# Output bias folded into the residual during the token stage, with a single-slot split remainder to pay for the space

A Trainium2 kernel in raw Bass, reviewed for correctness before it was run.

## The reference

~~~python
import numpy as np
import jax
import jax.numpy as jnp
def _softmax(x, axis=-1):
    return jax.nn.softmax(x, axis=axis)
def _gelu(x):
    return jax.nn.gelu(x, approximate=True)
def _silu(x):
    return jax.nn.silu(x)
def _sigmoid(x):
    return jax.nn.sigmoid(x)
def _layernorm(x, axis=-1, eps=1e-05):
    m = jnp.mean(x, axis=axis, keepdims=True)
    v = jnp.var(x, axis=axis, keepdims=True)
    return (x - m) / jnp.sqrt(v + eps)
def _scatter_add(tgt, idx, src, axis=0):
    return tgt.at[idx].add(src)
def _segment_sum(src, seg, n):
    return jax.ops.segment_sum(src, seg, n)
kernel_name = 'mk_recurrent_d1_jaxref_r4_9406a7'
def setup_inputs(seed: int=0):
    np.random.seed(seed)
    _w = jnp.asarray
    def _L0_attn_setup():
        import jax, jax.numpy as jnp
        import numpy as np
        import math
        EMBED_DIM = 256
        NUM_HEADS = 16
        HEAD_DIM = EMBED_DIM // NUM_HEADS
        key = jax.random.key(seed)
        ks = jax.random.split(key, 5)
        B, S, D = (2, 512, EMBED_DIM)
        s = 1.0 / math.sqrt(D)
        x = jax.random.normal(ks[0], (B, S, D), dtype=jnp.float32)
        W_qkv = jax.random.normal(ks[1], (3 * D, D), dtype=jnp.float32) * s
        b_qkv = jax.random.normal(ks[2], (3 * D,), dtype=jnp.float32) * 0.01
        W_out = jax.random.normal(ks[3], (D, D), dtype=jnp.float32) * s
        b_out = jax.random.normal(ks[4], (D,), dtype=jnp.float32) * 0.01
        return {'x': x, 'W_qkv': W_qkv, 'b_qkv': b_qkv, 'W_out': W_out, 'b_out': b_out}
    _L0_attn_in = _L0_attn_setup()
    def _L0_ffn_setup():
        import jax, jax.numpy as jnp
        import numpy as np
        B, S, H = (2, 1024, 256)
        I = 128
        E = 8
        TOPK = 2
        NGROUP = 2
        TOPK_GROUP = 1
        ROUTED_SCALE = 1.0
        def _silu(x):
            return x * jax.nn.sigmoid(x)
        key = jax.random.key(seed)
        ks = jax.random.split(key, 9)
        def w(k, shape, s=0.05):
            return jax.random.normal(k, shape, dtype=jnp.float32) * s
        return {'hidden_states': jax.random.normal(ks[0], (B, S, H), dtype=jnp.float32), 'router_weight': w(ks[1], (E, H)), 'correction_bias': w(ks[2], (E,)), 'w_gate': w(ks[3], (E, H, I)), 'w_up': w(ks[4], (E, H, I)), 'w_down': w(ks[5], (E, I, H)), 'sw_gate': w(ks[6], (H, I)), 'sw_up': w(ks[7], (H, I)), 'sw_down': w(ks[8], (I, H))}
    _L0_ffn_in = _L0_ffn_setup()
    _d = {'L0_attn_x': _L0_attn_in['x'], 'L0_attn_W_qkv': _L0_attn_in['W_qkv'], 'L0_attn_b_qkv': _L0_attn_in['b_qkv'], 'L0_attn_W_out': _L0_attn_in['W_out'], 'L0_attn_b_out': _L0_attn_in['b_out'], 'L0_ffn_router_weight': _L0_ffn_in['router_weight'], 'L0_ffn_correction_bias': _L0_ffn_in['correction_bias'], 'L0_ffn_w_gate': _L0_ffn_in['w_gate'], 'L0_ffn_w_up': _L0_ffn_in['w_up'], 'L0_ffn_w_down': _L0_ffn_in['w_down'], 'L0_ffn_sw_gate': _L0_ffn_in['sw_gate'], 'L0_ffn_sw_up': _L0_ffn_in['sw_up'], 'L0_ffn_sw_down': _L0_ffn_in['sw_down']}
    _x0 = _d['L0_attn_x']
    _d['L0_attn_x'] = jax.random.normal(jax.random.fold_in(jax.random.key(seed), 1), (4, 2048, 256), dtype=_x0.dtype)
    del _x0
    return _d
def reference(L0_attn_x, L0_attn_W_qkv, L0_attn_b_qkv, L0_attn_W_out, L0_attn_b_out, L0_ffn_router_weight, L0_ffn_correction_bias, L0_ffn_w_gate, L0_ffn_w_up, L0_ffn_w_down, L0_ffn_sw_gate, L0_ffn_sw_up, L0_ffn_sw_down):
    def _L0_attn_ref(x, W_qkv, b_qkv, W_out, b_out):
        import jax, jax.numpy as jnp
        import numpy as np
        import math
        EMBED_DIM = 256
        NUM_HEADS = 16
        HEAD_DIM = EMBED_DIM // NUM_HEADS
        B, S, D = x.shape
        H, Hd = (NUM_HEADS, HEAD_DIM)
        slopes = jnp.power(2.0, 8.0 * jnp.arange(0, -H, -1, dtype=jnp.float32) / H)
        qkv = x @ W_qkv.T + b_qkv
        qkv = qkv.reshape(B, S, 3, H, Hd).transpose(2, 0, 3, 1, 4)
        q, k, v = (qkv[0], qkv[1], qkv[2])
        scores = jnp.einsum('bhqd,bhkd->bhqk', q, k) / math.sqrt(Hd)
        pos = jnp.arange(S)
        rel = jnp.abs(pos[None, :] - pos[:, None]).astype(jnp.float32)
        bias = -slopes[:, None, None] * rel
        probs = jax.nn.softmax(scores + bias[None], axis=-1)
        out = jnp.einsum('bhqk,bhkd->bhqd', probs, v)
        out = out.transpose(0, 2, 1, 3).reshape(B, S, D)
        return out @ W_out.T + b_out
    def _L0_ffn_ref(hidden_states, router_weight, correction_bias, w_gate, w_up, w_down, sw_gate, sw_up, sw_down):
        import jax, jax.numpy as jnp
        import numpy as np
        B, S, H = (2, 1024, 256)
        I = 128
        E = 8
        TOPK = 2
        NGROUP = 2
        TOPK_GROUP = 1
        ROUTED_SCALE = 1.0
        def _silu(x):
            return x * jax.nn.sigmoid(x)
        b, s, h = hidden_states.shape
        x = hidden_states.reshape(-1, h)
        logits = x @ router_weight.T
        scores = jax.nn.sigmoid(logits)
        scores_for_choice = scores + correction_bias[None, :]
        e_per_g = E // NGROUP
        group_scores = jax.lax.top_k(scores_for_choice.reshape(-1, NGROUP, e_per_g), 2)[0].sum(-1)
        group_idx = jax.lax.top_k(group_scores, TOPK_GROUP)[1]
        group_mask = jax.nn.one_hot(group_idx, NGROUP, dtype=scores.dtype).sum(1)
        score_mask = jnp.repeat(group_mask, e_per_g, axis=1)
        masked = jnp.where(score_mask > 0, scores_for_choice, 0.0)
        topk_idx = jax.lax.top_k(masked, TOPK)[1]
        topk_w = jnp.take_along_axis(scores, topk_idx, axis=1)
        topk_w = topk_w / (topk_w.sum(-1, keepdims=True) + 1e-20)
        topk_w = topk_w * ROUTED_SCALE
        comb = (jax.nn.one_hot(topk_idx, E, dtype=x.dtype) * topk_w[..., None]).sum(1)
        g = jnp.einsum('th,ehi->tei', x, w_gate)
        u = jnp.einsum('th,ehi->tei', x, w_up)
        y = jnp.einsum('tei,eih->teh', _silu(g) * u, w_down)
        routed = jnp.einsum('teh,te->th', y, comb).reshape(b, s, h)
        shared = _silu(hidden_states @ sw_gate) * (hidden_states @ sw_up) @ sw_down
        return routed + shared
    x = L0_attn_x
    xn = _layernorm(x, axis=-1)
    s = _L0_attn_ref(xn, L0_attn_W_qkv, L0_attn_b_qkv, L0_attn_W_out, L0_attn_b_out)
    g = _silu(_L0_ffn_ref(xn, L0_ffn_router_weight, L0_ffn_correction_bias, L0_ffn_w_gate, L0_ffn_w_up, L0_ffn_w_down, L0_ffn_sw_gate, L0_ffn_sw_up, L0_ffn_sw_down))
    x = x + s * g
    return x
_drawn_inputs = setup_inputs
def setup_inputs(seed=0):
    import zlib
    import numpy as np
    out = dict(_drawn_inputs(seed))
    spreads = {}
    factors = {'L0_attn_b_qkv': 35.608,
     'L0_attn_b_out': 44.359,
     'L0_ffn_correction_bias': 14.972,
     'L0_ffn_router_weight': 3.602}
    for name, (base, spread) in spreads.items():
        noise = np.random.default_rng([zlib.crc32(name.encode()), seed]).standard_normal(out[name].shape)
        drawn = base * np.exp(spread * noise) if base else spread * noise
        out[name] = jnp.asarray(drawn.astype(out[name].dtype))
    for name, factor in factors.items():
        out[name] = (out[name] * factor).astype(out[name].dtype)
    return out
~~~

## The kernel before

This version passed the check below.

Parts that the change does not touch are left out, as marked.

~~~python
from contextlib import ExitStack
import numpy as np
import concourse.bass as bass
from concourse import mybir
ALU = mybir.AluOpType
ACT = mybir.ActivationFunctionType
AX = mybir.AxisListType
RMAX = bass.bass_isa.ReduceOp.max
F32 = mybir.dt.float32
BF16 = mybir.dt.bfloat16
F16 = mybir.dt.float16
U16 = mybir.dt.uint16
I32 = mybir.dt.int32
P = 128
B, S, D = 4, 2048, 256
H, HD = 16, 16
E, I = 8, 128
NE = E + 1
BH = B * H
DC = D // P
TB = 512
NBLK = B * S // TB
BPB = S // TB
TT = TB // P
KT = S // P
PAIRS = 6
RB = 12
RC = 3
RS = 13
R0 = RS + RC
ROWS = R0 + PAIRS * HD
DEPTH = 4
TILES = 2 * KT
RING = 3
XS = 2.0 ** 11
VW = 32
EXPERTS = (E, *range(E))
LIFT = 32.0
LEAST_RECIP, MOST_RECIP = 2.0 ** -100, 2.0 ** 48
QUARTER_AT, EXTREMES_AT, DIVIDE_AT = (3, 4, 5, 6), 7, 14
TURN_K_AT = 13
# ... lines 42 to 62 left out
def constants():
# ... lines 64 to 82 left out
    return {
# ... lines 84 to 86 left out
        "slopes": np.tile(slope[None], (P, 1)),
# ... lines 88 to 90 left out
        "lower": np.tile(low.reshape(1, E, E), (P, 1, 1)),
        "ident": np.eye(P, dtype=np.float32),
    }
class Room:
    def __init__(self, nc, ctx, tag, keep):
        self.nc, self.ctx, self.tag, self.whole = nc, ctx, tag, keep["whole"]
    def sb(self, name, shape, dt=F32):
        return self.ctx.enter_context(self.nc.sbuf_tensor(f"{name}_{self.tag}", shape, dt))
    def ps(self, name, shape, dt=F32):
        return self.ctx.enter_context(self.nc.psum_tensor(f"{name}_{self.tag}", shape, dt))
    def sem(self, name):
        return self.whole.enter_context(self.nc.semaphore(f"{name}_{self.tag}"))
class Steps:
    def __init__(self, engine, sem, per):
        self.engine, self.sem, self.per = engine, sem, per
    def begin(self, turn):
        self.turn, self.k = turn, 0
    def __call__(self, ins):
        self.k += 1
        ins.then_inc(self.sem, 1)
        self.engine.wait_ge(self.sem, self.turn * self.per + self.k)
    def end(self):
        assert self.k == self.per, (self.k, self.per)
def tokens_stage(nc, a, keep):
    x_all, gate_all = keep["x_all"], keep["gate_all"]
    with ExitStack() as ctx:
        r = Room(nc, ctx, "tok", keep)
# ... lines 118 to 122 left out
        w_gu = r.sb("w_gu", [P, 2, DC, 2, NE, I], F16)
        flat = gate_all[:].rearrange("p t d -> p (t d)")
        at_gu = NBLK * TT * D // 2
        at_qkv = at_gu + 2 * DC * NE * I
        at_r = at_qkv + DC * 3 * D
# ... lines 128 to 130 left out
        flat_gu = lambda c: flat[:, at_gu + 2 * c * NE * I:at_gu + 2 * (c + 1) * NE * I]
        size_gu = lambda c: flat[:, 2048 + 2 * c * NE * I:2048 + 2 * (c + 1) * NE * I]
        size_qkv, size_r = flat[:, 0:DC * 3 * D], flat[:, DC * 3 * D:DC * (3 * D + E)]
        peak = r.sb("peak", [P, 4])
        power = r.sb("power", [P, 4])
        scale = r.sb("scale", [P, 3])
        undo = r.sb("undo", [P, 3])
        undo_q = r.sb("undo_q", [P, 1])
        w_d = r.sb("w_d", [P, NE, D])
        b_qk = r.sb("b_qk", [P, 2 * DC])
        b_v = r.sb("b_v", [P, D])
        b_c = r.sb("b_c", [P, E])
        x = r.sb("x", [P, TT, D])
        v_block = r.sb("v_block", [P, H, TT, HD])
        xT = r.sb("xT", [P, 2, 2, DC, TB], F16)
        stats = r.sb("stats", [P, TT, 6])
        mv = r.sb("mv", [P, TT, 2])
        var = r.sb("var", [P, TT])
        std = r.sb("std", [P, TT])
        rstd = r.sb("rstd", [P, TT])
        qk = r.sb("qk", [P, 2 * DC, TB])
        rest = r.sb("rest", [P, 2, TB])
        parts = r.sb("parts", [P, 2, 3, TB], BF16)
        shift = r.sb("shift", [H, 3, TB], BF16)
        hid = r.sb("hid", [P, 2, TB])
        score = r.sb("score", [P, TT, E])
        choice = r.sb("choice", [P, TT, E])
        pair = r.sb("pair", [P, TT * 2, 6])
        group = r.sb("group", [P, TT * 2])
        gmask = r.sb("gmask", [P, TT, 2])
        beat = r.sb("beat", [P, TT, E, E])
        tie = r.sb("tie", [P, TT, E, E])
        rank = r.sb("rank", [P, TT, E])
        comb = r.sb("comb", [P, TT, E])
# ... lines 165 to 167 left out
        T = r.ps("T", [P, DC, TB])
        GU = r.ps("GU", [P, 4, TB])
        Y = r.ps("Y", [P, 2, TB])
        PRODUCTS = [(c, w, x) for c in range(DC) for w, x in ((0, 0), (0, 1), (1, 0))]
        ORDER = (2, 3, 0, 1)
        SPLIT_AT = {1: 1, 2: 2, 4: 3}
        OWN_AT, STATS_AT, NORM_AT, SHIFT_AT, TURN_AT = 4, 3, 5, 6, 7
        loaded = r.sem("loaded")
        x_in = r.sem("x_in")
        var_ready = r.sem("var_ready")
# ... lines 178 to 198 left out
        rest_ready = r.sem("rest_ready")
        part2 = r.sem("part2")
        part3 = r.sem("part3")
        parts_out = [r.sem(f"parts_out{n}") for n in range(2)]
        sig = r.sem("sig")
        own_ready = r.sem("own_ready")
        own_read = r.sem("own_read")
        shift_ready = r.sem("shift_ready")
        shift_out = r.sem("shift_out")
        gu_mm = r.sem("gu_mm")
        silu = r.sem("silu")
        hid_ready = r.sem("hid_ready")
        down_mm = r.sem("down_mm")
        added = r.sem("added")
        gate_out = r.sem("gate_out")
        dve_step = r.sem("dve_step")
        ln_step = r.sem("ln_step")
        wT = a["wT_qkv"].rearrange("(c p) n -> p c n", p=P)
        first_loads = [(ident[:], a["ident"]), (raw_qkv, wT), (raw_r, a["wT_router"].rearrange("(c p) n -> p c n", p=P))]
        gu_loads = []
        for c in range(DC):
            rows = slice(c * P, (c + 1) * P)
            for n, (w, sw) in enumerate((("w_gate", "sw_gate"), ("w_up", "sw_up"))):
                gu_loads += [(raw_gu[:, c, n, 0:E, :], a[w][:, rows, :].rearrange("e p i -> p e i")),
                             (raw_gu[:, c, n, E, :], a[sw][rows, :])]
        loads = [
            (b_qk[:], a["b_qkv"].rearrange("(c p) -> p c", p=P)[:, 0:2 * DC]),
            (b_v[:], a["b_qkv"].rearrange("(o n) -> o n", o=1)[:, 2 * D:3 * D].broadcast_to([P, D])),
            (b_c[:], a["correction_bias"].rearrange("(o n) -> o n", o=1).broadcast_to([P, E])),
            (head_of[:], a["head_of"]), (lower[:], a["lower"]),
            (w_d[:, 0:E, :], a["w_down"].rearrange("e i h -> i e h")),
            (w_d[:, E, :], a["sw_down"]),
        ]
        ALL_LOADED = 16 * len(loads)
        x_rows = a["x"].rearrange("b s d -> (b s) d")
        q_parts = keep["q_parts"].rearrange("(n p d) s -> n p d s", p=3, d=HD)
        k_parts = keep["k_parts"].rearrange("(n p d) s -> n p d s", p=3, d=HD)
        v_rows = keep["values"].rearrange("(n p) k -> p n k", p=P)
        shifts = keep["shifts"].rearrange("(n p) s -> n p s", p=RC)
        with nc.Block() as block:
            @block.sync
            def _(sp):
                def load_x(j):
                    sp.dma_start(x_all[:, bass.ds(j * TT, TT), :], x_rows[bass.ds(j * TB, TB), :].rearrange("(t p) d -> p t d", p=P)).then_inc(x_in, 16)
                def store_parts(b, g):
                    j = b * BPB + g
                    for k, m in enumerate(ORDER):
                        dst = (q_parts if m < DC else k_parts)[bass.ds(b * H + 8 * (m % DC), 8), :, :, g * TB:(g + 1) * TB]
                        sp.wait_ge(part1, 4 * j + k + 1)
                        sp.wait_ge(part2, 4 * j + k + 1)
                        sp.wait_ge(part3, 4 * j + k + 1)
                        for n in range(3):
                            sp.dma_start(dst[:, n], parts[:, k % 2, n, :]).then_inc(parts_out[k % 2], 16)
                        if k == 0:
                            sp.wait_ge(v_out, j + 2)
                            sp.dma_start(v_rows[:, bass.ds(b * H, H), g * TT * HD:(g + 1) * TT * HD],
                                         v_block[:].rearrange("p h t d -> p h (t d)")).then_inc(v_stored, 16)
                    sp.wait_ge(shift_ready, j + 1)
                    for n in range(3):
                        sp.dma_start(shifts[bass.ds(b * H, H), n, g * TB:(g + 1) * TB], shift[:, n, :]).then_inc(shift_out, 16)
                load_x(0)
                with nc.allow_non_contiguous_dma(reason="512 biases, once"):
                    for group, sem in ((first_loads, raw_in), (gu_loads[:4], raw_gu_in[0]), (gu_loads[4:], raw_gu_in[1]), (loads, loaded)):
                        for dst, src in group:
                            sp.dma_start(dst, src).then_inc(sem, 16)
# ... lines 264 to 273 left out
                for n in range(2):
                    sp.wait_ge(parts_out[n], 16 + 96 * NBLK)
                sp.wait_ge(shift_out, 16 + 48 * NBLK)
                sp.wait_ge(v_stored, 16 + 16 * NBLK)
            @block.tensor
            def _(pe):
# ... lines 280 to 317 left out
                def body(j, par, last):
# ... lines 319 to 323 left out
                    mm.then_inc(v_mm, 1)
                    pe.wait_ge(gate_out, j + 1)
                    for t in range(TT):
                        for k, (c, w, x) in enumerate(PRODUCTS):
# ... lines 328 to 331 left out
                    pe.wait_ge(w_low, 2 + DC)
                    pe.wait_ge(loaded, ALL_LOADED)
                    gate_up(j, par, 0)
                    for e in range(1, NE):
# ... lines 336 to 339 left out
                        if e == OWN_AT:
                            pe.wait_ge(own_ready, j + 1)
                            pe.wait_ge(v_out, j + 2)
                            for c in range(DC):
                                mm = pe.matmul(T[0:H, 0, :], head_of[:, c, :], qk[:, DC + c, :], start=(c == 0), stop=(c == DC - 1))
                            mm.then_inc(own_mm, 1)
                    if not last:
# ... lines 347 to 351 left out
                pe.wait_ge(w_low, 2)
                k_chunks(0, 0)
                with pe.Fori(0, NBLK // 2 - 1) as i:
                    body(2 * i, 0, False)
                    body(2 * i + 1, 1, False)
                body(NBLK - 2, 0, False)
                body(NBLK - 1, 1, True)
            @block.gpsimd
            def _(pool):
                for n, (lo, hi) in enumerate(((0, 2), (2, 3))):
                    pool.wait_ge(peaked, n + 1)
                    nc.gpsimd.partition_all_reduce(power[:, lo:hi], peak[:, lo:hi], P, RMAX).then_inc(topped, 1)
                with pool.Fori(0, NBLK) as j:
                    for k, m in enumerate(ORDER):
                        pool.wait_ge(part1, 4 * j + k + 1)
                        pool.wait_ge(qk_out, 4 * j + k + 1)
                        nc.gpsimd.tensor_tensor(rest[:, k % 2, :], qk[:, m, :], parts[:, k % 2, 0, :],
                                                ALU.subtract).then_inc(rest_ready, 1)
                        pool.wait_ge(part2, 4 * j + k + 1)
                        pool.wait_ge(rest_ready, 4 * j + k + 1)
                        nc.gpsimd.tensor_tensor(parts[:, k % 2, 2, :], rest[:, k % 2, :], parts[:, k % 2, 1, :],
                                                ALU.subtract).then_inc(part3, 1)
            @block.scalar
            def _(act):
                def high(n, dst, src):
                    nc.scalar.activation(dst, src, ACT.Copy, scale=scale[:, n:n + 1]).then_inc(w_high, 1)
                def size(dst, src):
                    nc.scalar.activation(dst, src, ACT.Abs).then_inc(sized, 1)
                def root():
                    return nc.scalar.activation(std[:], var[:], ACT.Sqrt)
                def split(j, k):
                    act.wait_ge(qk_out, 4 * j + k + 1)
                    act.wait_ge(parts_out[k % 2], 96 * j + 48 * (k // 2) + 16)
                    nc.scalar.copy(parts[:, k % 2, 0, :], qk[:, ORDER[k], :]).then_inc(part1, 1)
                    act.wait_ge(rest_ready, 4 * j + k + 1)
                    nc.scalar.copy(parts[:, k % 2, 1, :], rest[:, k % 2, :]).then_inc(part2, 1)
                def sum_of(j):
                    return gate_all[:, bass.ds(j * TT, TT), :].rearrange("p t d -> p (t d)")
                def take_xT(j, par):
                    act.wait_ge(turned, j + 1)
                    for c in range(DC):
                        nc.scalar.activation(xT[:, par, 0, c, :], T[:, c, :], ACT.Copy, scale=XS).then_inc(xT_high, 1)
                def body(j, par, last):
                    split(j, 0)
                    for e in range(NE):
                        act.wait_ge(gu_mm, NE * j + e + 1)
                        act.wait_ge(down_mm, NE * j + max(e - 1, 0) + 1)
                        nc.scalar.activation(hid[:, e % 2, :], GU[:, 2 * (e % 2), :], ACT.Silu,
# ... lines 400 to 404 left out
                        if e == 1:
                            act.wait_ge(down_mm, NE * j + 1 + 1)
                            nc.scalar.copy(sum_of(j), Y[:].rearrange("p a n -> p (a n)")).then_inc(added, 1)
                        if e in SPLIT_AT:
                            split(j, SPLIT_AT[e])
                        if e == TURN_AT and not last:
                            take_xT(j + 1, 1 - par)
# ... lines 412 to 414 left out
                    act.wait_ge(added, NE * (j + 1))
                    nc.scalar.activation(sum_of(j), sum_of(j), ACT.Silu).then_inc(gate_out, 1)
                act.sem_inc(parts_out[0], 16)
                act.sem_inc(parts_out[1], 16)
# ... lines 419 to 432 left out
                for c in range(DC):
                    high(2, w_gu[:, 0, c].rearrange("p w e i -> p (w e i)"), flat_gu(c))
                with act.Fori(0, NBLK // 2 - 1) as i:
                    body(2 * i, 0, False)
                    body(2 * i + 1, 1, False)
                body(NBLK - 2, 0, False)
                body(NBLK - 1, 1, True)
            @block.vector
            def _(dve):
                v = nc.vector
                step = Steps(dve, dve_step, 17)
                ln = Steps(dve, ln_step, 3)
                once = Steps(dve, r.sem("dve_once"), 10)
                once.begin(0)
                def peaks(n, sizes, count):
                    dve.wait_ge(sized, count)
                    return v.tensor_reduce(peak[:, n:n + 1], sizes, AX.X, ALU.max)
                def scales(lo, hi, n):
                    dve.wait_ge(topped, n + 1)
                    top, mask = power[:, lo:hi], 0x7F800000
                    once(v.tensor_scalar(top, top, 2.0 ** -96, None, ALU.max))
                    once(v.tensor_scalar(top.bitcast(I32), top.bitcast(I32), mask, None, ALU.bitwise_and))
                    v.tensor_scalar(undo[:, lo:hi], top, 2.0 ** -14 / XS, None, ALU.mult)
                    once(v.reciprocal(scale[:, lo:hi], top))
                    once(v.tensor_scalar(scale[:, lo:hi], scale[:, lo:hi], 2.0 ** 14, None, ALU.mult))
                    v.tensor_scalar(undo_q[:], undo[:, 0:1], HD ** -0.5, None, ALU.mult).then_inc(scaled, 1)
                def low_part(n, w, raw):
                    dve.wait_ge(w_high, n + 1)
                    v.scalar_tensor_tensor(out=w[:, 1], in0=raw, scalar=scale[:, n:n + 1], in1=w[:, 0],
                                           op0=ALU.mult, op1=ALU.subtract).then_inc(w_low, 1)
                def tile_of(j, t):
                    return x_all[:, bass.ds(j * TT + t, 1), :].rearrange("p o d -> p (o d)")
                def ln_stats(j):
                    ln.begin(j)
                    dve.wait_ge(x_in, 16 * (j + 1))
                    for t in range(TT):
# ... lines 469 to 473 left out
                    ln(last)
                    v.tensor_scalar(var[:], mv[:, :, 1], 1e-5, None, ALU.add).then_inc(var_ready, 1)
                def ln_apply(j):
                    dve.wait_ge(std_ready, j + 1)
                    ln(v.reciprocal(rstd[:], std[:]))
                    for t in range(TT):
                        ins = v.tensor_scalar(x[:, t, :], tile_of(j, t), mv[:, t, 0:1], rstd[:, t:t + 1], ALU.subtract, ALU.mult)
                    ins.then_inc(xn_ready, 1)
                    ln.end()
# ... lines 483 to 519 left out
                def shifts_of(j):
                    own = qk[0:H, DC, :]
                    dve.wait_ge(own_mm, j + 2)
                    v.tensor_scalar(own, T[0:H, 0, :], -1.0, -LIFT, ALU.mult, ALU.add).then_inc(own_read, 1)
                    dve.wait_ge(own_read, j + 2)
                    dve.wait_ge(shift_out, 48 * j + 16)
# ... lines 526 to 535 left out
                def body(j, par, last):
                    step.begin(j)
                    for k, m in enumerate(ORDER):
# ... lines 539 to 541 left out
                        v.tensor_scalar(qk[:, m, :], GU[:, m, :], undo_q[:] if m < DC else undo[:, 0:1], b_qk[:, m:m + 1],
                                        ALU.mult, ALU.add).then_inc(qk_out, 1)
                    dve.wait_ge(v_mm, j + 1)
                    dve.wait_ge(v_stored, 16 * j + 16)
# ... lines 546 to 550 left out
                    for e in range(NE):
                        dve.wait_ge(silu, NE * j + e + 1)
                        v.scalar_tensor_tensor(out=hid[:, e % 2, :], in0=GU[:, 2 * (e % 2) + 1, :], scalar=undo[:, 2:3],
                                               in1=hid[:, e % 2, :], op0=ALU.mult, op1=ALU.mult).then_inc(hid_ready, 1)
                        if e == 0:
                            rivals(j)
# ... lines 557 to 574 left out
                    weigh(j, NE - 1)
                    step.end()
                dve.sem_inc(v_out, 1)
                dve.sem_inc(v_stored, 16)
                dve.sem_inc(gate_out, 1)
                dve.sem_inc(own_mm, 1)
                dve.sem_inc(own_read, 1)
# ... lines 582 to 590 left out
                for c in range(DC):
                    half = peaks(2 + c, size_gu(c), 3 + c)
                once(half)
                v.tensor_tensor(peak[:, 2:3], peak[:, 2:3], peak[:, 3:4], ALU.max).then_inc(peaked, 1)
                scales(2, 3, 1)
                for c in range(DC):
                    dve.wait_ge(w_high, 2 + c + 1)
                    low = w_gu[:, 1, c].rearrange("p w e i -> p (w e i)")
                    high = w_gu[:, 0, c].rearrange("p w e i -> p (w e i)")
                    v.scalar_tensor_tensor(out=low, in0=flat_gu(c), scalar=scale[:, 2:3], in1=high,
                                           op0=ALU.mult, op1=ALU.subtract).then_inc(w_low, 1)
                dve.wait_ge(loaded, ALL_LOADED)
                once(v.tensor_scalar(b_qk[:, 0:DC], b_qk[:, 0:DC], HD ** -0.5, None, ALU.mult))
                once.end()
                with dve.Fori(0, NBLK // 2 - 1) as i:
                    body(2 * i, 0, False)
                    body(2 * i + 1, 1, False)
                body(NBLK - 2, 0, False)
                body(NBLK - 1, 1, True)
def load_stacks(engine, a, keep, n, Q, K, sem, shifted=True):
    q, k = keep["q_parts"], keep["k_parts"]
    first, head = n * (3 * HD), n % H
    engine.dma_start(Q[0:RS, :].bitcast(U16), a["q_rows"][bass.ds(head * RS, RS), :]).then_inc(sem, 16)
    engine.dma_start(K[0:R0, :].bitcast(U16), a["k_rows"][bass.ds(head * R0, R0), :]).then_inc(sem, 16)
    if shifted:
        engine.dma_start(Q[RS:R0, :], keep["shifts"][bass.ds(n * RC, RC), :]).then_inc(sem, 16)
    at = R0
    for part in range(3):
        rows = (3 - part) * HD
        engine.dma_start(Q[at:at + rows, :], q[bass.ds(first, rows), :]).then_inc(sem, 16)
        same = k[bass.ds(first + part * HD, HD), :].unsqueeze(0).broadcast_to([3 - part, HD, S])
        engine.dma_start(K[at:at + rows, :], same).then_inc(sem, 16)
        at += rows
LOADS = 16 * 9
def attention_stage(nc, a, keep, tag):
    SLOT, BACK = ring_slots()
    with ExitStack() as ctx:
        r = Room(nc, ctx, tag, keep)
        Q = [r.sb(f"Q{n}", [ROWS, S], BF16) for n in range(2)]
        K = [[r.sb(f"K{n}{s}", [ROWS, S], BF16) for s in range(2)] for n in range(2)]
        V_raw = [r.sb(f"V_raw{n}", [P, KT, HD]) for n in range(2)]
        V = [r.sb(f"V{n}", [P, KT, VW]) for n in range(2)]
# ... lines 633 to 643 left out
        SC = r.ps("SC", [P, RING, 2, TB])
        O = r.ps("O", [P, 2, TB])
# ... lines 646 to 663 left out
        with nc.Block() as block:
            @block.sync
            def _(sp):
                def load_v(n, par):
                    sp.dma_start(V_raw[par][:].rearrange("p t d -> p (t d)"), keep["values"][bass.ds(n * P, P), :]).then_inc(v_loaded[par], 16)
                def store(n, par):
                    sp.wait_ge(recip_ready, 4 * (n + 1))
                    lines = keep["recips"][bass.ds(n * BPB, BPB), :]
                    sp.dma_start(lines, recip[HD:P:VW, :]).then_inc(recip_out, 16)
                    sp.wait_ge(recip_out, 16 * (n + 1))
                    sp.dma_start(recip_all[:], lines.unsqueeze(1).broadcast_to([BPB, VW, TB])).then_inc(recip_in, 16)
                    sp.wait_ge(divided, n + 1)
                    sp.dma_start(keep["heads"][bass.ds(n * P, P), :], out[par][:]).then_inc(o_out[par], 16)
                load_stacks(sp, a, keep, 0, Q[0], K[0][0], stacks_in[0])
                for dst, src in ((side[:], a["side"]), (fold[:], a["fold"]), (slopes[:], a["slopes"]), (chosen[:], a["chosen"])):
                    sp.dma_start(dst, src).then_inc(loaded, 16)
                load_v(0, 0)
                load_stacks(sp, a, keep, 1, Q[1], K[1][0], stacks_in[1])
# ... lines 682 to 693 left out
            @block.gpsimd
            def _(pool):
                def stage_v(turn, par):
                    pool.wait_ge(v_loaded[par], 16 * (turn + 1))
                    nc.gpsimd.tensor_copy(V[par][:, :, 0:HD], V_raw[par][:]).then_inc(v_in, 1)
                for n in range(2):
                    nc.gpsimd.memset(V[n][:], 1.0)
                nc.gpsimd.drain().then_inc(v_ones, 1)
                pool.wait_ge(v_ones, 1)
                for par in range(2):
                    stage_v(0, par)
                with pool.Fori(1, BH // 2) as i:
                    for par in range(2):
                        pool.wait_ge(pv, KT * (2 * i + par - 1) + DEPTH)
                        stage_v(i, par)
            @block.tensor
            def _(pe):
# ... lines 711 to 751 left out
                body(BH // 2 - 1, True)
                pe.wait_ge(loaded, 64)
                pe.wait_ge(step, 4)
                pe.matmul(SC[0:1, 0, 0, 0:1], fine[:], chosen[:], start=True, stop=True).then_inc(counted, 1)
            @block.scalar
# ... lines 757 to 774 left out
            def _(dve):
                v = nc.vector
                def turn_k(n, turn, par):
                    dve.wait_ge(stacks_in[par], LOADS * (turn + 1))
                    v.tensor_scalar(K[par][1][:], K[par][0][:], side[:], None, ALU.mult).then_inc(k_turned, 1)
                def fold_bias(n, par, kt):
                    bank, at = kt // TT, kt % TT * P
# ... lines 782 to 784 left out
                    v.scalar_tensor_tensor(out=sc, in0=fold[:, 0:TB - at], scalar=slopes[:, bass.ds(n % H, 1)],
                                           in1=sc, op0=ALU.mult, op1=ALU.add).then_inc(folded, 1)
                def read_out(n, turn, par):
                    dve.wait_ge(pv, KT * (n + 1) + DEPTH)
# ... lines 789 to 799 left out
                def divide(n, par):
                    dve.wait_ge(recip_in, 16 * (n + 1))
                    v.tensor_tensor(out[par][:], out[par][:], recip_all[:], ALU.mult).then_inc(divided, 1)
                def body(i, last, first=False):
                    for par in range(2):
# ... lines 805 to 823 left out
                v.memset(most[:], 1.0).then_inc(extreme, 1)
                dve.wait_ge(loaded, 64)
                turn_k(0, 0, 0)
                fold_bias(0, 0, 0)
# ... lines 828 to 846 left out
def maximum_stage(nc, a, keep):
    with ExitStack() as ctx:
        r = Room(nc, ctx, "max", keep)
        Q = r.sb("Q", [ROWS, S], BF16)
        K = [r.sb(f"K{s}", [ROWS, S], BF16) for s in range(2)]
# ... lines 852 to 858 left out
        SC = r.ps("SC", [P, BPB, TB])
        T = r.ps("T", [P, TB])
# ... lines 861 to 863 left out
        PER = KT + 5
        shifts = keep["shifts"].rearrange("(n p) (t q) -> n p t q", p=RC, q=P)
        with nc.Block() as block:
            @block.gpsimd
            def _(pool):
                nc.gpsimd.memset(Q[:], 0.0).then_inc(zeroed, 1)
            @block.scalar
            def _(act):
                for dst, src in ((fold[:], a["fold"]), (slopes[:], a["slopes"]), (side[:], a["side"]), (ident[:], a["ident"])):
                    act.dma_start(dst, src).then_inc(loaded, 16)
            @block.sync
            def _(sp):
                sp.wait_ge(zeroed, 1)
                load_stacks(sp, a, keep, 0, Q, K[0], stacks_in, shifted=False)
                def store(n):
                    sp.wait_ge(step, PER * (n + 1))
                    for p in range(RC):
                        sp.dma_start(shifts[bass.ds(n, 1), p, :, :], parts[:, p, :]).then_inc(shift_out, 16)
                with sp.Fori(0, BH - 1) as n:
                    store(n)
# ... lines 884 to 887 left out
            def _(pe):
                pe.wait_ge(loaded, 64)
                with pe.Fori(0, BH) as n:
                    pe.wait_ge(stacks_in, (LOADS - 16) * (n + 1))
# ... lines 892 to 902 left out
            def _(dve):
                v = nc.vector
                steps = Steps(dve, step, PER)
                dve.sem_inc(topped, 1)
                dve.sem_inc(shift_out, 16)
                dve.wait_ge(loaded, 64)
                with dve.Fori(0, BH) as n:
                    steps.begin(n)
                    dve.wait_ge(stacks_in, (LOADS - 16) * (n + 1))
                    v.tensor_scalar(K[1][:], K[0][:], side[:], None, ALU.mult).then_inc(k_turned, 1)
                    for qt in range(KT):
                        dve.wait_ge(scored, KT * n + qt + 1)
                        at = qt % TT * P
                        sc = SC[:, qt // TT, at:TB]
                        steps(v.scalar_tensor_tensor(out=sc, in0=fold[:, 0:TB - at], scalar=slopes[:, bass.ds(n % H, 1)],
                                                     in1=sc, op0=ALU.mult, op1=ALU.add))
                        v.tensor_reduce(top[:, qt:qt + 1], SC[:], AX.XY, ALU.max).then_inc(topped, 1)
                    dve.wait_ge(turned, n + 1)
                    dve.wait_ge(shift_out, 16 * RC * n + 16)
                    steps(v.tensor_scalar(neg[:], T[0:KT, 0:P], -1.0, None, ALU.mult))
                    steps(v.tensor_copy(parts[:, 0, :], neg[:]))
                    steps(v.tensor_tensor(neg[:], neg[:], parts[:, 0, :], ALU.subtract))
                    steps(v.tensor_copy(parts[:, 1, :], neg[:]))
                    steps(v.tensor_tensor(parts[:, 2, :], neg[:], parts[:, 1, :], ALU.subtract))
                    steps.end()
def output_stage(nc, a, keep, out_dram):
    x_all, gate_all = keep["x_all"], keep["gate_all"]
    with ExitStack() as ctx:
        r = Room(nc, ctx, "out", keep)
        w_o = r.sb("w_o", [P, DC, D])
        b_o = r.sb("b_o", [P, D])
        o = r.sb("o", [P, BPB, DC, TB])
        y = r.sb("y", [P, BPB, TT, D])
        Z = r.ps("Z", [P, 2, 2, TB])
        loaded = r.sem("loaded")
        block_in = [r.sem(f"block_in{n}") for n in range(BPB)]
        projected = r.sem("projected")
        done = r.sem("done")
        stored = [r.sem(f"stored{n}") for n in range(BPB)]
        step = r.sem("step")
        IN = 16 * DC
        heads = keep["heads"].rearrange("(n g r) q -> n g r q", g=BPB, r=VW)
        results = out_dram.rearrange("b s d -> (b s) d")
        with nc.Block() as block:
            @block.sync
            def _(sp):
                sp.dma_start(w_o[:], a["wT_out"].rearrange("(c p) n -> p c n", p=P)).then_inc(loaded, 16)
                sp.dma_start(b_o[:], a["b_out"].rearrange("(o n) -> o n", o=1).broadcast_to([P, D])).then_inc(loaded, 16)
                with sp.Fori(0, B) as b:
                    for g in range(BPB):
                        j, u = b * BPB + g, g
                        sp.wait_ge(done, j + 1)
                        sem = block_in[u]
                        for c in range(DC):
                            sp.dma_start(o[:, u, c, :], heads[bass.ds(b * H + 8 * c, 8), g, 0:HD, :]).then_inc(sem, 16)
            @block.scalar
            def _(act):
                with act.Fori(0, B) as b:
                    for g in range(BPB):
                        j, u = b * BPB + g, g
                        act.wait_ge(done, j + 1 + BPB)
                        act.dma_start(results[bass.ds(j * TB, TB), :].rearrange("(t p) d -> p t d", p=P), y[:, u]).then_inc(stored[u], 16)
                for u in range(BPB):
                    act.wait_ge(stored[u], 16 * (B + 1))
            @block.tensor
            def _(pe):
                pe.wait_ge(loaded, 32)
                with pe.Fori(0, B) as b:
                    for g in range(BPB):
                        j, u = b * BPB + g, g
                        pe.wait_ge(block_in[u], IN * (b + 1))
                        pe.wait_ge(done, j + 3)
                        for t in range(TT):
                            for c in range(DC):
                                mm = pe.matmul(Z[:, u % 2, t // 2, t % 2 * D:(t % 2 + 1) * D], o[:, u, c, t * P:(t + 1) * P],
                                               w_o[:, c, :], start=(c == 0), stop=(c == DC - 1))
                        mm.then_inc(projected, 1)
            @block.vector
            def _(dve):
                v = nc.vector
                steps = Steps(dve, step, 2 * BPB)
                def finish(b, g):
                    j, u = b * BPB + g, g
                    dve.wait_ge(projected, j + 1)
                    dve.wait_ge(stored[u], 16 * b + 16)
                    yy = y[:, u]
                    steps(v.tensor_tensor(yy, Z[:, u % 2].rearrange("p a (b d) -> p (a b) d", d=D),
                                          b_o[:].unsqueeze(1).broadcast_to([P, TT, D]), ALU.add))
                    steps(v.tensor_tensor(yy, yy, gate_all[:, bass.ds(j * TT, TT), :], ALU.mult))
                    v.tensor_tensor(yy, yy, x_all[:, bass.ds(j * TT, TT), :], ALU.add).then_inc(done, 1)
                dve.sem_inc(done, BPB)
                for u in range(BPB):
                    dve.sem_inc(stored[u], 16)
                dve.wait_ge(loaded, 32)
                with dve.Fori(0, B) as b:
                    steps.begin(b)
                    for g in range(BPB):
                        finish(b, g)
                    steps.end()
def build(nc, a, out):
    with ExitStack() as ctx:
        scratch = lambda name, shape, dt: nc.dram_tensor(name, shape, dt).ap()
        keep = {
            "whole": ctx,
            "x_all": ctx.enter_context(nc.sbuf_tensor("x_all", [P, NBLK * TT, D], F32)),
            "gate_all": ctx.enter_context(nc.sbuf_tensor("gate_all", [P, NBLK * TT, D], F32)),
            "redo": ctx.enter_context(nc.sbuf_tensor("redo", [1, 1], I32)),
# ... lines 1010 to 1018 left out
        redo = nc.values_load(keep["redo"][0:1, 0:1], min_val=0, max_val=1)
        with nc.If(redo != 0):
            maximum_stage(nc, a, keep)
            attention_stage(nc, a, keep, "top")
        output_stage(nc, a, keep, out)
NAMES = {
    "x": "L0_attn_x", "b_qkv": "L0_attn_b_qkv", "b_out": "L0_attn_b_out",
    "correction_bias": "L0_ffn_correction_bias", "w_gate": "L0_ffn_w_gate", "w_up": "L0_ffn_w_up",
    "w_down": "L0_ffn_w_down", "sw_gate": "L0_ffn_sw_gate", "sw_up": "L0_ffn_sw_up", "sw_down": "L0_ffn_sw_down",
}
TURNED = {"wT_qkv": "L0_attn_W_qkv", "wT_out": "L0_attn_W_out", "wT_router": "L0_ffn_router_weight"}
def kernel(**inputs):
    import concourse.bacc as bacc
    from concourse.bass_utils import run_bass_kernel_spmd
    nc = bacc.Bacc("TRN2", target_bir_lowering=False, num_devices=1)
# ... lines 1034 to 1036 left out
    a = {k: nc.dram_tensor(f"in_{k}", v.shape, mybir.dt.from_np(v.dtype), kind="ExternalInput").ap()
         for k, v in arrays.items()}
    out = nc.dram_tensor("out", (B, S, D), F32, kind="ExternalOutput").ap()
# ... lines 1040 to 1043 left out
~~~

## The change

The output stage computed `(Z + b_o) * gate + x`, three vector passes per block. The change uses `(Z + b) * g + x = Z * g + (x + b * g)` and adds `b * g` into `x_all` while the token stage is still running. GpSimd does this one block behind, and the vector engine does it for the last block, so the output stage needs only two passes. `rest` shrinks to one slot, which pays exactly for `b_o` and `gated_b`.

~~~diff
--- before.py
+++ after.py
@@ -139,8 +139,10 @@
         w_d = r.sb("w_d", [P, NE, D])
         b_qk = r.sb("b_qk", [P, 2 * DC])
         b_v = r.sb("b_v", [P, D])
         b_c = r.sb("b_c", [P, E])
+        b_o = r.sb("b_o", [P, D])
+        gated_b = r.sb("gated_b", [P, 1, D])
         x = r.sb("x", [P, TT, D])
         v_block = r.sb("v_block", [P, H, TT, HD])
         xT = r.sb("xT", [P, 2, 2, DC, TB], F16)
         stats = r.sb("stats", [P, TT, 6])
@@ -148,9 +150,9 @@
         var = r.sb("var", [P, TT])
         std = r.sb("std", [P, TT])
         rstd = r.sb("rstd", [P, TT])
         qk = r.sb("qk", [P, 2 * DC, TB])
-        rest = r.sb("rest", [P, 2, TB])
+        rest = r.sb("rest", [P, TB])
         parts = r.sb("parts", [P, 2, 3, TB], BF16)
         shift = r.sb("shift", [H, 3, TB], BF16)
         hid = r.sb("hid", [P, 2, TB])
         score = r.sb("score", [P, TT, E])
@@ -212,8 +214,9 @@
         added = r.sem("added")
         gate_out = r.sem("gate_out")
         dve_step = r.sem("dve_step")
         ln_step = r.sem("ln_step")
+        pool_step = r.sem("pool_step")
         wT = a["wT_qkv"].rearrange("(c p) n -> p c n", p=P)
         first_loads = [(ident[:], a["ident"]), (raw_qkv, wT), (raw_r, a["wT_router"].rearrange("(c p) n -> p c n", p=P))]
         gu_loads = []
         for c in range(DC):
@@ -223,8 +226,9 @@
                              (raw_gu[:, c, n, E, :], a[sw][rows, :])]
         loads = [
             (b_qk[:], a["b_qkv"].rearrange("(c p) -> p c", p=P)[:, 0:2 * DC]),
             (b_v[:], a["b_qkv"].rearrange("(o n) -> o n", o=1)[:, 2 * D:3 * D].broadcast_to([P, D])),
+            (b_o[:], a["b_out"].rearrange("(o n) -> o n", o=1).broadcast_to([P, D])),
             (b_c[:], a["correction_bias"].rearrange("(o n) -> o n", o=1).broadcast_to([P, E])),
             (head_of[:], a["head_of"]), (lower[:], a["lower"]),
             (w_d[:, 0:E, :], a["w_down"].rearrange("e i h -> i e h")),
             (w_d[:, E, :], a["sw_down"]),
@@ -360,18 +364,33 @@
             def _(pool):
                 for n, (lo, hi) in enumerate(((0, 2), (2, 3))):
                     pool.wait_ge(peaked, n + 1)
                     nc.gpsimd.partition_all_reduce(power[:, lo:hi], peak[:, lo:hi], P, RMAX).then_inc(topped, 1)
-                with pool.Fori(0, NBLK) as j:
+                def split(j):
                     for k, m in enumerate(ORDER):
                         pool.wait_ge(part1, 4 * j + k + 1)
                         pool.wait_ge(qk_out, 4 * j + k + 1)
-                        nc.gpsimd.tensor_tensor(rest[:, k % 2, :], qk[:, m, :], parts[:, k % 2, 0, :],
+                        nc.gpsimd.tensor_tensor(rest[:], qk[:, m, :], parts[:, k % 2, 0, :],
                                                 ALU.subtract).then_inc(rest_ready, 1)
                         pool.wait_ge(part2, 4 * j + k + 1)
                         pool.wait_ge(rest_ready, 4 * j + k + 1)
-                        nc.gpsimd.tensor_tensor(parts[:, k % 2, 2, :], rest[:, k % 2, :], parts[:, k % 2, 1, :],
+                        nc.gpsimd.tensor_tensor(parts[:, k % 2, 2, :], rest[:], parts[:, k % 2, 1, :],
                                                 ALU.subtract).then_inc(part3, 1)
+                def add_bias(j):
+                    steps.begin(j)
+                    pool.wait_ge(gate_out, j + 1 + 1)
+                    for t in range(TT):
+                        tiles = bass.ds(j * TT + t, 1)
+                        steps(nc.gpsimd.tensor_tensor(gated_b[:], gate_all[:, tiles, :],
+                                                      b_o[:].unsqueeze(1), ALU.mult))
+                        steps(nc.gpsimd.tensor_tensor(x_all[:, tiles, :], x_all[:, tiles, :], gated_b[:], ALU.add))
+                    steps.end()
+                steps = Steps(pool, pool_step, 2 * TT)
+                split(0)
+                pool.wait_ge(loaded, ALL_LOADED)
+                with pool.Fori(1, NBLK) as j:
+                    split(j)
+                    add_bias(j - 1)
             @block.scalar
             def _(act):
                 def high(n, dst, src):
                     nc.scalar.activation(dst, src, ACT.Copy, scale=scale[:, n:n + 1]).then_inc(w_high, 1)
@@ -383,9 +402,9 @@
                     act.wait_ge(qk_out, 4 * j + k + 1)
                     act.wait_ge(parts_out[k % 2], 96 * j + 48 * (k // 2) + 16)
                     nc.scalar.copy(parts[:, k % 2, 0, :], qk[:, ORDER[k], :]).then_inc(part1, 1)
                     act.wait_ge(rest_ready, 4 * j + k + 1)
-                    nc.scalar.copy(parts[:, k % 2, 1, :], rest[:, k % 2, :]).then_inc(part2, 1)
+                    nc.scalar.copy(parts[:, k % 2, 1, :], rest[:]).then_inc(part2, 1)
                 def sum_of(j):
                     return gate_all[:, bass.ds(j * TT, TT), :].rearrange("p t d -> p (t d)")
                 def take_xT(j, par):
                     act.wait_ge(turned, j + 1)
@@ -441,9 +460,9 @@
             def _(dve):
                 v = nc.vector
                 step = Steps(dve, dve_step, 17)
                 ln = Steps(dve, ln_step, 3)
-                once = Steps(dve, r.sem("dve_once"), 10)
+                once = Steps(dve, r.sem("dve_once"), 12)
                 once.begin(0)
                 def peaks(n, sizes, count):
                     dve.wait_ge(sized, count)
                     return v.tensor_reduce(peak[:, n:n + 1], sizes, AX.X, ALU.max)
@@ -600,14 +619,18 @@
                     v.scalar_tensor_tensor(out=low, in0=flat_gu(c), scalar=scale[:, 2:3], in1=high,
                                            op0=ALU.mult, op1=ALU.subtract).then_inc(w_low, 1)
                 dve.wait_ge(loaded, ALL_LOADED)
                 once(v.tensor_scalar(b_qk[:, 0:DC], b_qk[:, 0:DC], HD ** -0.5, None, ALU.mult))
-                once.end()
                 with dve.Fori(0, NBLK // 2 - 1) as i:
                     body(2 * i, 0, False)
                     body(2 * i + 1, 1, False)
                 body(NBLK - 2, 0, False)
                 body(NBLK - 1, 1, True)
+                tiles = slice((NBLK - 1) * TT, NBLK * TT)
+                dve.wait_ge(gate_out, NBLK + 1)
+                once(v.tensor_tensor(x[:], gate_all[:, tiles, :], b_o[:].unsqueeze(1).broadcast_to([P, TT, D]), ALU.mult))
+                once(v.tensor_tensor(x_all[:, tiles, :], x_all[:, tiles, :], x[:], ALU.add))
+                once.end()
 def load_stacks(engine, a, keep, n, Q, K, sem, shifted=True):
     q, k = keep["q_parts"], keep["k_parts"]
     first, head = n * (3 * HD), n % H
     engine.dma_start(Q[0:RS, :].bitcast(U16), a["q_rows"][bass.ds(head * RS, RS), :]).then_inc(sem, 16)
@@ -929,9 +952,8 @@
     x_all, gate_all = keep["x_all"], keep["gate_all"]
     with ExitStack() as ctx:
         r = Room(nc, ctx, "out", keep)
         w_o = r.sb("w_o", [P, DC, D])
-        b_o = r.sb("b_o", [P, D])
         o = r.sb("o", [P, BPB, DC, TB])
         y = r.sb("y", [P, BPB, TT, D])
         Z = r.ps("Z", [P, 2, 2, TB])
         loaded = r.sem("loaded")
@@ -946,9 +968,8 @@
         with nc.Block() as block:
             @block.sync
             def _(sp):
                 sp.dma_start(w_o[:], a["wT_out"].rearrange("(c p) n -> p c n", p=P)).then_inc(loaded, 16)
-                sp.dma_start(b_o[:], a["b_out"].rearrange("(o n) -> o n", o=1).broadcast_to([P, D])).then_inc(loaded, 16)
                 with sp.Fori(0, B) as b:
                     for g in range(BPB):
                         j, u = b * BPB + g, g
                         sp.wait_ge(done, j + 1)
@@ -965,9 +986,9 @@
                 for u in range(BPB):
                     act.wait_ge(stored[u], 16 * (B + 1))
             @block.tensor
             def _(pe):
-                pe.wait_ge(loaded, 32)
+                pe.wait_ge(loaded, 16)
                 with pe.Fori(0, B) as b:
                     for g in range(BPB):
                         j, u = b * BPB + g, g
                         pe.wait_ge(block_in[u], IN * (b + 1))
@@ -979,22 +1000,20 @@
                         mm.then_inc(projected, 1)
             @block.vector
             def _(dve):
                 v = nc.vector
-                steps = Steps(dve, step, 2 * BPB)
+                steps = Steps(dve, step, BPB)
                 def finish(b, g):
                     j, u = b * BPB + g, g
                     dve.wait_ge(projected, j + 1)
                     dve.wait_ge(stored[u], 16 * b + 16)
                     yy = y[:, u]
                     steps(v.tensor_tensor(yy, Z[:, u % 2].rearrange("p a (b d) -> p (a b) d", d=D),
-                                          b_o[:].unsqueeze(1).broadcast_to([P, TT, D]), ALU.add))
-                    steps(v.tensor_tensor(yy, yy, gate_all[:, bass.ds(j * TT, TT), :], ALU.mult))
+                                          gate_all[:, bass.ds(j * TT, TT), :], ALU.mult))
                     v.tensor_tensor(yy, yy, x_all[:, bass.ds(j * TT, TT), :], ALU.add).then_inc(done, 1)
                 dve.sem_inc(done, BPB)
                 for u in range(BPB):
                     dve.sem_inc(stored[u], 16)
-                dve.wait_ge(loaded, 32)
                 with dve.Fori(0, B) as b:
                     steps.begin(b)
                     for g in range(BPB):
                         finish(b, g)
~~~

## The check

The check is the build for the chip, then a run in the instruction-level simulator with its race detector on. The run must end, and the outputs must be finite and agree with the reference within bounds. The ways it can end:

A. it passes
B. a data race: two accesses to the same memory (SBUF, PSUM or DRAM) that nothing orders, a PSUM bank conflict among them
C. a semaphore race: a wait that different increments can meet, or an increment or clear that is not ordered with a wait and can change what the wait sees
D. deadlock or hang: instructions wait on each other for ever, whether the build finds the cycle, the simulator stops, or the run times out
E. NaN or inf turns up in an output or on the way
F. wrong values: finite, but they differ from the reference by more than the check allows
G. a read of memory that was never written or still holds another tile's data, or an access out of bounds
H. the build refuses the kernel: no space, an operand or instruction that the hardware rules do not allow, or a check of the builder such as low-precision accumulation
I. the chip stops the program with an error

## The review, before the run

**`rest` with one slot.** GpSimd writes it, ACT reads it for part 1, and GpSimd reads it for part 2.
- ACT's read follows `act.wait_ge(rest_ready, 4 * j + k + 1)`.
- GpSimd issues the second subtract only after `pool.wait_ge(part2, 4 * j + k + 1)`, so ACT has finished reading before chunk k+1 overwrites `rest`. The second slot gave no overlap across engines.
- What remains is GpSimd against itself: the subtract into `parts[:, k % 2, 2, :]` reads `rest`, and the next GpSimd compute instruction writes it.
- The waits between them, on `part1` and `qk_out`, do not depend on `part3` of chunk k. The two-slot version had a later `rest_ready` wait in between.
- This is a write after a read on one engine, over the same partitions. The Trainium skill's GPSIMD Engine Reference says each core finishes its share of one instruction before starting the next, and its stale-read warning concerns data that another core wrote. The order therefore holds, provided the detector honours it. This place deserves the least trust.

**`x_all`, blocks 0 to 14.** `add_bias(j - 1)` runs for j = 1..15.
- Its wait is `gate_out >= (j-1) + 2`. The vector engine contributes one credit and ACT one per block, so this value means the SiLU of block j-1 is done.
- That SiLU follows `added`, the expert matmuls, the transposes and `xn_ready`, hence `ln_apply(j-1)`, the last old reader of those columns. The DMA that loaded them is ordered through the `x_in` wait.
- The normalisation calls in flight read later blocks, in disjoint columns.

**`x_all`, block 15.** The vector engine waits for `gate_out >= NBLK + 1 = 17`, which is 1 + 16. It reuses `x`, whose PE readers finished long before along the same chain. No block is missed or done twice.

**`gate_all`.** GpSimd reads a block only after its in-place SiLU. ACT and the vector engine are by then on other blocks. The staged raw weights lie in the upper half and are consumed before the loop.

**`gated_b`.** `steps` waits after every multiply and every add, so both the read after the write and the reuse are ordered.

**`b_o`.** It joins `loads`, and `ALL_LOADED` follows `len(loads)`. GpSimd waits for that total before its loop, and the vector engine already did.

**Counts.**
- `pool_step`: 4 tiles × 2 = 8 = `2 * TT` per turn. The target `(j-1)*8 + k` starts at turn 0.
- `once`: 10 before, plus 2, matches 12. The counter is not restarted in between.
- Output `steps`: one call in each of four blocks = `BPB`.
- Output `loaded`: one DMA remains, and PE waits for 16. The vector engine no longer reads anything loaded there.

**Deadlock.** `split(j)` precedes `add_bias(j - 1)`. ACT signals `gate_out` for block j-1 before it starts `split(j, 0)`, so GpSimd's new wait is already satisfied or needs nothing from GpSimd. ACT's next split waits for eight small GpSimd instructions at most.

**Space.** `rest` loses 512 × 4 = 2048 bytes per partition. `b_o` and `gated_b` add 1024 each. The total is unchanged in a nearly full stage.

**Operands.** The GpSimd operands are all `[P, 1, D]` in SBUF, with no PSUM. The tile index `(j-1)*TT + t` runs from 0 to 59, inside 64. Register-offset operands on GpSimd compute are new among the visible lines, but the form matches that used on ACT and the vector engine. The output multiply has one PSUM input and matching `[P, 4, 256]` shapes.

**Output stage.** `Z` reuse still rests on `done >= j + 3`, and `done` still follows the last read. `y` still waits for `stored`.

**Numerics.** The product is distributed over the sum and the fp32 sum is associated differently, so only fp32 rounding changes. `redo` repeats attention, not the token stage, so the bias is added once.

Chances: A 77%, B 12%, C 2%, D 2%, E 1%, F 2%, G 1%, H 3%, I 0%.

Forecast: A

## The result

The version failed with a data race.

~~~text
RaceCondition: Single-core race (core 0)
WRITE(rest_tok) without proper synchronization with prior op READ(rest_tok) which is Pool instruction #10, but this WRITE is only synchronized with Pool instructions through #9.
Prior Instruction I-1750 :  PL TensorTensor wait:S[rest_ready_tok]>=1 out=[dt.bfloat16@parts_tok_set+1024:[[3072, 128], [1, 512]]] in=[dt.float32@rest_tok_set:[[512, 128], [1, 512]], dt.bfloat16@parts_tok_set+512:[[3072, 128], [1, 512]]] op=AluOpType.subtract  update:S[part3_tok]++1
Current Instruction I-1753 :  PL TensorTensor wait:S[qk_out_tok]>=2 out=[dt.float32@rest_tok_set:[[512, 128], [1, 512]]] in=[dt.float32@qk_tok_set+1536:[[2048, 128], [1, 512]], dt.bfloat16@parts_tok_set+1536:[[3072, 128], [1, 512]]] op=AluOpType.subtract  update:S[rest_ready_tok]++1
~~~

## The repair

A later version passed the same check. Against the failing version:

~~~diff
--- before.py
+++ after.py
@@ -369,18 +369,19 @@
                     for k, m in enumerate(ORDER):
                         pool.wait_ge(part1, 4 * j + k + 1)
                         pool.wait_ge(qk_out, 4 * j + k + 1)
                         nc.gpsimd.tensor_tensor(rest[:], qk[:, m, :], parts[:, k % 2, 0, :],
                                                 ALU.subtract).then_inc(rest_ready, 1)
                         pool.wait_ge(part2, 4 * j + k + 1)
                         pool.wait_ge(rest_ready, 4 * j + k + 1)
                         nc.gpsimd.tensor_tensor(parts[:, k % 2, 2, :], rest[:], parts[:, k % 2, 1, :],
                                                 ALU.subtract).then_inc(part3, 1)
+                        pool.wait_ge(part3, 4 * j + k + 1)
                 def add_bias(j):
                     steps.begin(j)
                     pool.wait_ge(gate_out, j + 1 + 1)
                     for t in range(TT):
                         tiles = bass.ds(j * TT + t, 1)
                         steps(nc.gpsimd.tensor_tensor(gated_b[:], gate_all[:, tiles, :],
                                                       b_o[:].unsqueeze(1), ALU.mult))
                         steps(nc.gpsimd.tensor_tensor(x_all[:, tiles, :], x_all[:, tiles, :], gated_b[:], ALU.add))
                     steps.end()
~~~

## Why

**The fault.** `rest` went from two slots to one, and nothing makes GpSimd wait for its own last read of `rest` before it writes `rest` again.

**Placing the message.** The prior instruction writes `parts` at element 1024, which is slot 0, part 2. It carries a wait of `rest_ready` >= 1, and 4*j + k + 1 = 1 gives j = 0, k = 0. It is the second subtract of that trip and reads `rest`. The current instruction reads `qk` at 1536 = 3*512, so m = 3 = `ORDER[1]`. Its wait of `qk_out` >= 2 gives j = 0, k = 1. It is the first subtract of the next trip and writes `rest`.

**What GpSimd knows at that write.**
- In trip k = 0 its waits are `part1`, `qk_out`, `part2` and `rest_ready` >= 1. The last is met by that trip's first subtract, which fits "only synchronized with Pool instructions through #9".
- The second subtract, #10, increments only `part3`. SP waits on `part3`; GpSimd does not.
- In trip k = 1 GpSimd waits for `part1` >= 2. ACT gives that increment after `parts_out[1]` >= 16, the initial credit. It therefore does not depend on the stores of slot 0, which follow `part3`.
- `qk_out` >= 2 comes from the vector engine. Some of its waits are left out above, but the tool found no ordering through them.

**Why two slots passed.** With `rest[:, k % 2, :]`, the first reuse of slot 0 is at k = 2. By then trip k = 1 had waited for `rest_ready` >= 2, the completion of an instruction issued after #10. A second path also existed. At k = 2 ACT waits for `parts_out[0]` >= 48 + 16 = 64, so the three stores of slot 0 are complete. SP issued them only after `part3` >= 1. Both paths cover a distance of two trips. One slot needs a distance of one.

**The repair.** The added line is `pool.wait_ge(part3, 4 * j + k + 1)`. Only the second subtract increments `part3`, once per trip, so this value is reached exactly when the subtract just issued completes. The next write to `rest` then follows a completed read. This orders the access itself and cures the race; it does not merely quiet the check. It adds no cycle, because the awaited instruction has already passed its own waits. Standing inside the k loop, it also covers k = 3 to the next block, including `split(0)` to `split(1)`, where no `add_bias` stands between.

**Not involved.** `add_bias`, the moved `b_o`, the `once` count of 12, the last-block update and the shorter output stage are unchanged in the version that passed.

**Not settled.** The tool stopped at the first race, so it does not show which later trips would also have been reported. By the visible lines, k = 1 to 2 and k = 2 to 3 lack the order in the same way (not run separately). The exact numbering behind #9 and #10 is not counted out here.

## On a chip

Harm on a chip looks unlikely but is not settled, since no chip run is shown. Both instructions cover the same 128 partitions, and the Trainium skill's GPSIMD Engine Reference says each core starts the next instruction when it has finished its share of the last and works on its own 16 partitions. By that account a core should not overwrite `rest` before its own read is done; the page's measured stale reads concern data written by a different core.

## The review in hindsight

The review found the exact pair of accesses, called it the place deserving least trust, and gave B 12%. It then closed the suspicion with "The order therefore holds, provided the detector honours it." That proviso was never checked, although the check runs with the race detector on. In-order work per core was taken as an ordering the detector would probably accept.

The code pointed the other way. GpSimd already waits on its own `rest_ready` before its second subtract, and the new `gated_b` code waits through `steps` after its add before the next multiply overwrites the tile. The review counted that same-engine wait as what makes "the reuse" ordered for `gated_b`, yet accepted its absence for `rest`, subject to that proviso.

It also noted that "The two-slot version had a later `rest_ready` wait in between". That was one of the two orderings lost. "The second slot gave no overlap across engines" is true, but the slot's worth here was the distance it put between read and rewrite. A search for a `part3` wait on GpSimd would have found none before the repair.

## What to carry to other kernels

When a buffer loses a slot, recompute the reuse distance and find, for each last reader, a wait that covers the shorter distance, readers on the writing engine included. A two-slot ring may be ordered only by waits that fall one trip later or by another two-slot ring. In hand-synchronised code under this race detector, program order on GpSimd did not order a read before the next write of the same buffer. A wait on the last reader's own completion semaphore did.
